# A change to a kernel

A Trainium2 kernel in raw Bass. Each change is traced through the code before it is run; then its result is given, and at the end why.

## The inputs

From the reference program:

~~~python
kernel_name = 'mk_metaformer_d1_conv_nhwc256_r2_977fab'
~~~

The reference program's inputs, by name, type and shape:

~~~text
x: float32 [4, 32, 32, 128]
L0_conv_w_offset: float32 [3, 3, 128, 27]
L0_conv_b_offset: float32 [27]
L0_conv_filt: float32 [128, 128, 3, 3]
L0_ffn_gate_w: float32 [128, 8]
L0_ffn_gate_b: float32 [8]
L0_ffn_W1: float32 [8, 128, 256]
L0_ffn_b1: float32 [8, 256]
L0_ffn_W2: float32 [8, 256, 128]
L0_ffn_b2: float32 [8, 128]
~~~

## The kernel

This version passes the check below. Parts that the changes do not touch are left out, as marked.

~~~python
from contextlib import ExitStack
import concourse.bass as bass
from concourse import mybir
F32 = mybir.dt.float32
BF16 = mybir.dt.bfloat16
I32 = mybir.dt.int32
U32 = mybir.dt.uint32
ALU = mybir.AluOpType
ACT = mybir.ActivationFunctionType
AX_X = mybir.AxisListType.X
P = 128
IMAGES, SIDE = 4, 32
C = 128
TAPS = 9
OFFS = 3 * TAPS
TILE = 4
TILES = SIDE // TILE
BANDS = IMAGES * SIDE // TILE
BPI = BANDS // IMAGES
REACH = 2
HALO = REACH + 1
# ... lines 22 to 27 stand in the diff
PAIRS = (TAPS + 1) // 2
TT = TILE * TILE
UNITS = [512, 512, 128]
GROUPS = [3, 3, 2]
EXPERTS, HID = 8, 256
HALVES = HID // P
BLOCK = 256
SUBS = BLOCK // P
REGION = P * BANDS + BLOCK
BLOCKS = (2 * P * BANDS + EXPERTS * (BLOCK - 1)) // BLOCK
ROW = C + 1
W_UP = HID + HALVES
WROW = W_UP + HALVES * C + C
# ... lines 41 to 43 left out
T_TRI = T_THRESH + P * BANDS // BLOCK
T_BLK = T_TRI + EXPERTS * EXPERTS
# ... lines 46 to 52 stand in the diff
    import numpy as np
    p = np.arange(P)
    dy, dx = (p % TT) // TILE, p % TILE
# ... lines 56 to 95 left out
def program(nc, x_rows, x_tiles, w_offset, b_offset, filt, gate_w, gate_b, experts,
            rel, spread, fold, base, ident, before, table, dest, padding, out):
    with ExitStack() as ctx:
        def sb(name, shape, dt=F32):
            return ctx.enter_context(nc.sbuf_tensor(name, shape, dt))
        def sem(name):
            return ctx.enter_context(nc.semaphore(name))
        xpad = nc.dram_tensor("xpad", [IMAGES, PADDED, PADDED, C], F32, kind="Internal").ap()
        routed = nc.dram_tensor("routed", [EXPERTS * REGION + BLOCK, ROW], F32, kind="Internal").ap()
# ... lines 105 to 108 left out
        fold_sb = sb("fold_sb", [P, OFFS])
        ident_sb = sb("ident_sb", [P, P])
# ... lines 111 to 116 left out
        padding_sb = sb("padding_sb", [P, SUBS, ROW], I32)
        woff_sb = sb("woff_sb", [C, TAPS, 32])
        boff_sb = sb("boff_sb", [P, OFFS])
        filt_sb = sb("filt_sb", [C, TAPS, C])
        gw_sb = sb("gw_sb", [C, EXPERTS])
        gb_sb = sb("gb_sb", [P, EXPERTS])
        w_all = sb("w_all", [P, EXPERTS, WROW])
# ... lines 124 to 145 stand in the diff
        hat = sb("hat", [P, 2, TAPS * HATS])
        rest = sb("rest", [P, 2, TAPS * HATS])
# ... lines 148 to 150 left out
        S = sb("S", [Q, 2, TAPS * P])
        xwin = sb("xwin", [Q, 2, TILES, C])
# ... lines 153 to 163 left out
        over = sb("over", [P, 2 * TAPS])
# ... lines 165 to 207 left out
        res = sb("res", [P, 2, GB, C])
        bank = [ctx.enter_context(nc.psum_tensor(f"bank{n}", [P, 512], F32)) for n in range(8)]
# ... lines 210 to 217 stand in the diff
            "t_psum xn2T_ready l_psum base_free base_loaded idx_ready gathered gsum_ready g_psum samp_slow "
            "route stashed place_psum place_ready placed_ready slot_f_ready slot_ready payload_ready scat_even scat_odd "
            "exp_in exp_out share_step count_psum plan_step plan_ready idle_written pads_written "
            "w_in_0 w_in_1 w_in_2 rows_in_0 rows_in_1 rows_in_2 rowsT_psum rowsT_ready h_psum h_ready y_psum2 y_ready2 to_ready y_done "
            "back_even back_odd sent_0 sent_1 sent_2 res_step stored_even stored_odd"
        ).split():
# ... lines 224 to 226 left out
        def image_view(bank_ap):
            return bank_ap.rearrange("c (r w) -> c r w", w=SIDE)
# ... lines 229 to 231 left out
        def settle(eng):
            eng.sem_inc(s.settled, 1)
# ... lines 234 to 251 left out
        w_arrived = (s.w_in_0, s.w_in_1, s.w_in_2)
        rows_arrived = (s.rows_in_0, s.rows_in_1, s.rows_in_2)
# ... lines 254 to 259 stand in the diff
        def at_least(eng, semaphore, value):
            if not isinstance(value, int) or value > 0:
                eng.wait_ge(semaphore, value)
# ... lines 263 to 303 stand in the diff
            for e in range(EXPERTS):
                row = sp.value_load(pad_row[0:1, e:e + 1], min_val=e * REGION, max_val=e * REGION + P * BANDS)
                sp.dma_start(routed[bass.ds(row, BLOCK), :].rearrange("(j p) w -> p j w", p=P),
                             padding_sb[:, :, :].bitcast(F32)).then_inc(s.pads_written, 16)
            def load_rows(turn, place):
                i, slot, uses = block_at(turn, place)
                row = sp.value_load(blk_i[0:1, i, 0:1], min_val=0, max_val=EXPERTS * REGION)
                at_least(sp, s.rowsT_psum, i - 2)
# ... lines 312 to 314 left out
            sp.wait_ge(s.idle_written, 16)
# ... lines 316 to 343 left out
        @block.gpsimd
# ... lines 345 to 351 stand in the diff
            nc.gpsimd.memset(mask[:, :, :, :], 1.0).then_inc(s.zeroed, 1)
            nc.gpsimd.memset(hat3[:, :, TAPS, :], 0.0).then_inc(s.zeroed, 1)
            nc.gpsimd.memset(every_sb[:, :], 1.0).then_inc(s.zeroed, 1)
            nc.gpsimd.memset(seen[:, 0, :], 0.0).then_inc(s.zeroed, 1)
            pool.wait_ge(s.consts_loaded, 16 * N_CONSTS)
            nc.gpsimd.tensor_copy(spread_sb[:, :, :], spread_f[:, :, :]).then_inc(s.tables_ready, 1)
            nc.gpsimd.tensor_copy(identb_sb[:, :], ident_sb[:, :]).then_inc(s.tables_ready, 1)
            nc.gpsimd.tensor_copy(before_sb[:, :], before_f[:, :]).then_inc(s.tables_ready, 1)
            def distances(b, par):
                o = offs[:, b, 0:2 * TAPS].rearrange("p (yx k one) -> p k yx one", yx=2, one=1)
                d = dist[:, par, :].rearrange("p (k yx j) -> p k yx j", k=TAPS, yx=2)
                r = rel_sb[:, :].rearrange("p (k yx j) -> p k yx j", k=TAPS, yx=2)
                nc.gpsimd.tensor_tensor(d, o.broadcast_to([P, TAPS, 2, WIN]), r, ALU.add
                                        ).then_inc(s.dist_ready, 1)
            def split(b, par):
                h3 = hat3[:, par, 0:TAPS, :].rearrange("p k (part h) -> p part k h", part=PARTS)
                h = hat[:, par, :].rearrange("p (k h) -> p k h", k=TAPS)
                r = rest[:, par, :].rearrange("p (k h) -> p k h", k=TAPS)
                pool.wait_ge(s.hi_ready, b + 1)
                nc.gpsimd.tensor_tensor(r, h, h3[:, 0], ALU.subtract).then_inc(s.pool_step, 1)
                nc.gpsimd.tensor_tensor(h3[:, 1], h, h3[:, 0], ALU.subtract).then_inc(s.pool_step, 1)
                pool.wait_ge(s.pool_step, b * 2 + 2)
                nc.gpsimd.tensor_tensor(h3[:, 2], r, h3[:, 1], ALU.subtract).then_inc(s.hat3_ready, 1)
# ... lines 375 to 384 left out
            def scatter(b, par):
                pool.wait_ge(s.slot_ready, b + 1)
                settle(pool)
                pool.wait_ge(s.payload_ready, b * 2 + 2)
                settle(pool)
                for c2 in range(2):
# ... lines 391 to 396 stand in the diff
                    pool.wait_ge(s.idx_ready, b + 1)
                    settle(pool)
                    for c4 in range(4):
                        for k in range(TAPS):
                            nc.gpsimd.indirect_dma_start(
                                corner[:, c4, k, :], None, xpad.rearrange("m r w c -> (m r w) c"),
                                bass.IndirectOffsetOnAxis(idx[:, c4, k:k + 1], 0)).then_inc(s.gathered, 16)
# ... lines 404 to 407 left out
                with pool.Fori(1, BANDS // 2) as i:
# ... lines 409 to 418 stand in the diff
                    if not known or b + 2 < BANDS:
                        split(b + 2, par)
# ... lines 421 to 424 left out
                    if not known or b + 3 < BANDS:
                        distances(b + 3, 1 - par)
# ... lines 427 to 451 left out
        def _(act):
            def load(dst, src, loaded):
                act.dma_start(dst, src).then_inc(loaded, 16)
            def rows_of(ap, n):
                return ap.rearrange("(one o) -> one o", one=1).broadcast_to([P, n])
            early, late = s.early_loaded, s.consts_loaded
            load(ident_sb[:, :], ident, early)
            act.wait_ge(s.zeroed, 2)
            load(woff_sb[:, :, 0:OFFS], w_offset.rearrange("a b c o -> c (a b) o"), early)
            load(boff_sb[:, :], rows_of(b_offset, OFFS), early)
            load(fold_sb[:, :], fold, early)
            load(rel_sb[:, :], rel, late)
            load(spread_f[:, :, :], spread.rearrange("r (f q) -> r f q", f=4), late)
            load(before_f[:, :], before, late)
            load(table_sb[:, :], table, late)
            load(dest_sb[:, :, :], dest, late)
            load(padding_sb[:, :, :], padding, late)
# ... lines 469 to 501 stand in the diff
                                     hat[:, par, :].rearrange("p (k h) -> p k h", k=TAPS),
                                     ACT.Copy).then_inc(s.hi_ready, 1)
            def evacuate_hatT(b):
                act.wait_ge(s.hatT_psum, b + 1)
                nc.scalar.activation(hatT[:, :, :],
                                     bank4b[0:2 * SLOT, 0:PAIRS * P].rearrange("r (i t) -> r i t", i=PAIRS),
                                     ACT.Copy).then_inc(s.hatT_ready, 1)
            def copy_y(b, par, u):
# ... lines 510 to 512 left out
                nc.scalar.activation(ysp[:, slot, 0:n], bank[slot][0:Q, 0:n], ACT.Copy).then_inc(s.y_ready, 1)
# ... lines 514 to 516 left out
            def evacuate_samples(b, par, g):
                at_least(act, s.e_psum, b - 1)
                act.wait_ge(s.samp_psum, b * 3 + g + 1)
                nc.scalar.activation(
                    sample_view(par, g),
                    bank[5 + (par + g) % 2][:, 0:GROUPS[g] * TAPS * TT].rearrange(
                        "c (t k p) -> c t k p", k=TAPS, p=TT), ACT.Copy).then_inc(s.samp_act, 1)
            def std_band(b, par):
                act.wait_ge(s.mean1_ready, b + 1)
                nc.scalar.activation(sd1[:, par:par + 1], mv1[:, par, 1:2], ACT.Sqrt,
                                     bias=eps_t[:, :]).then_inc(s.std1_ready, 1)
# ... lines 528 to 533 stand in the diff
                    for par in range(2):
                        b = i * 2 + par
                        for k in range(TAPS):
                            act.wait_ge(s.g_psum, b * TAPS + k + 1)
                            nc.scalar.activation(samp[:, par, k, :], bank[k % 2][:, 0:P], ACT.Copy
                                                 ).then_inc(s.samp_slow, 1)
# ... lines 540 to 548 stand in the diff
                    copy_y(b, par, 1)
# ... lines 550 to 552 left out
                    if not known or b + 2 < BANDS:
                        hi_part(b + 2, par)
# ... lines 555 to 572 left out
            def load_weights(turn, place):
# ... lines 574 to 577 left out
                act.dma_start(w_blk[:, slot, :], w_all[:, e, 0:W_UP]).then_inc(w_arrived[slot], 16)
            def evacuate_rows(turn, place):
# ... lines 580 to 582 left out
                nc.scalar.activation(rowsT[:, slot, :], bank[slot][:, 0:BLOCK], ACT.Copy).then_inc(s.rowsT_ready, 1)
            def gelu(turn, place):
                i, slot, uses = block_at(turn, place)
                act.wait_ge(s.h_psum, i + 1)
                at_least(act, s.y_psum2, i - 2)
                for h in range(HALVES):
                    nc.scalar.activation(hid[:, slot, h, :], bank[3 + slot][:, h * BLOCK:(h + 1) * BLOCK], ACT.Gelu,
                                         bias=w_blk[:, slot, HID + h:HID + h + 1]).then_inc(s.h_ready, 1)
            def block_step(turn, place):
                if not is_last(turn, place):
                    evacuate_rows(turn, place + 1)
# ... lines 594 to 599 stand in the diff
            evacuate_rows(0, 0)
            block_loop(act, block_step)
# ... lines 602 to 653 stand in the diff
                                               ALU.mult, ALU.max).then_inc(s.dve_hat, 1)
                dve.wait_ge(s.dve_hat, b * 2 + 1)
                nc.vector.tensor_scalar(tent[:, par, :], tent[:, par, :], -1.0, 0.0, ALU.add, ALU.min
                                        ).then_inc(s.dve_hat, 1)
                dve.wait_ge(s.dve_hat, b * 2 + 2)
                nc.vector.tensor_tensor(
                    hat[:, par, :].rearrange("p (k j) -> p k j", j=WIN),
                    tent[:, par, :].rearrange("p (k j) -> p k j", j=WIN),
                    mask[:, b, :, :].rearrange("p k yx -> p (k yx)").unsqueeze(2).broadcast_to([P, 2 * TAPS, WIN]),
                    ALU.mult).then_inc(s.hat_ready, 1)
            def multiply(b, par, u):
# ... lines 665 to 667 left out
                slot, n, c0 = (par + u) % 2, UNITS[u], sum(UNITS[:u])
                nc.vector.tensor_tensor(S[:, par, c0:c0 + n], ysp[:, slot, 0:n], bank[2 + slot][0:Q, 0:n],
                                        ALU.mult).then_inc(s.S_ready, 1)
# ... lines 671 to 678 left out
            def residual(b, par):
                dve.wait_ge(s.e_psum, b + 1)
                nc.vector.tensor_tensor(x1[:, b, :], x1[:, b, :], bank[7][:, 0:C], ALU.add).then_inc(s.x1_ready, 1)
                dve.wait_ge(s.x1_ready, b + 1)
                settle(dve)
                nc.vector.bn_stats(st1[:, par, :], x1[:, b, :]).then_inc(s.dve_stat, 1)
# ... lines 685 to 687 left out
            def normalise(b, par):
                dve.wait_ge(s.std1_ready, b + 1)
                nc.vector.reciprocal(rs1[:, par:par + 1], sd1[:, par:par + 1]).then_inc(s.dve_rstd, 1)
# ... lines 691 to 693 left out
                nc.vector.tensor_scalar(xn2[:, par, :], x1[:, b, :], mv1[:, par, 0:1], rs1[:, par:par + 1],
                                        ALU.subtract, ALU.mult).then_inc(s.xn2_ready, 1)
# ... lines 696 to 719 left out
            def place_rows(b, par):
                dve.wait_ge(s.place_psum, b + 1)
                nc.vector.tensor_tensor(place[:, :], bank[7][:, 256:256 + EXPERTS],
                                        table_sb[:, T_REGION:T_REGION + EXPERTS], ALU.add).then_inc(s.place_ready, 1)
                dve.wait_ge(s.place_ready, b + 1)
                nc.vector.tensor_tensor(placed[:, :, :], chosen[:, par, :, :],
                                        place[:, :].unsqueeze(1).broadcast_to([P, 2, EXPERTS]), ALU.mult
                                        ).then_inc(s.placed_ready, 1)
                dve.wait_ge(s.placed_ready, b + 1)
                at_least(dve, s.slot_ready, b)
                if not isinstance(b, int) or b >= 2:
                    dve.wait_ge((s.scat_even, s.scat_odd)[par],
                                (b // 2) * 32 if isinstance(b, int) else (b - par) * 16)
# ... lines 733 to 741 stand in the diff
                def gathered_band(b, par):
# ... lines 743 to 779 left out
                    dve.sem_inc(s.base_free, 1)
# ... lines 781 to 785 left out
                dve.sem_inc(s.base_free, 1)
                for b in range(2):
                    gathered_band(b, b)
                with dve.Fori(1, BANDS // 2) as i:
# ... lines 790 to 797 stand in the diff
                    multiply(b, par, 1)
# ... lines 799 to 801 left out
                    if not known or b + 2 < BANDS:
                        hats(b + 2, par)
# ... lines 804 to 864 left out
            nc.vector.tensor_reduce(e_sum[:, :], e_all[:, :, :], AX_X, ALU.add).then_inc(s.share_step, 1)
            dve.wait_ge(s.share_step, 1)
            nc.vector.reciprocal(share[:, 0, :], e_sum[:, :]).then_inc(s.share_step, 1)
            dve.wait_ge(s.share_step, 2)
            nc.vector.tensor_tensor(share[:, 1, :], e_all[:, :, 1], share[:, 0, :], ALU.mult).then_inc(s.share_step, 1)
# ... lines 870 to 877 left out
            def finish(turn, place):
# ... lines 879 to 882 left out
                b2_row = w_all[:, e, WROW - C:].unsqueeze(1).broadcast_to([P, SUBS, C])
                nc.vector.tensor_tensor(y[:, slot, :, :], bank[slot][:, BLOCK:2 * BLOCK].rearrange(
                    "p (j c) -> p j c", c=C), b2_row, ALU.add).then_inc(s.y_ready2, 1)
                dve.wait_ge(s.to_ready, i + 1)
                nc.vector.tensor_copy(to_b[:, slot, :], to_a[:, slot, :]).then_inc(s.y_done, 1)
            def block_step(turn, place):
                if not is_first(turn, place):
# ... lines 890 to 895 stand in the diff
            dve.wait_ge(s.share_step, 3)
            def combine(g, par, first):
                dve.wait_ge((s.back_even, s.back_odd)[par], g * 16 + (32 - 16 * par))
                if not first:
                    dve.wait_ge((s.stored_even, s.stored_odd)[par], g * 8 - 8 * par)
                for j in range(GB):
                    b = g * GB + j
                    nc.vector.scalar_tensor_tensor(res[:, par, j, :], y_back[:, par, 0, j, :], share[:, 0, bass.ds(b, 1)],
                                                   x1[:, b, :], ALU.mult, ALU.add).then_inc(s.res_step, 1)
                dve.wait_ge(s.res_step, g * (2 * GB) + GB)
                for j in range(GB):
                    b = g * GB + j
                    nc.vector.scalar_tensor_tensor(res[:, par, j, :], y_back[:, par, 1, j, :], share[:, 1, bass.ds(b, 1)],
                                                   res[:, par, j, :], ALU.mult, ALU.add).then_inc(s.res_step, 1)
            combine(0, 0, True)
            combine(1, 1, True)
            with dve.Fori(1, BANDS // GB // 2) as i:
                combine(i * 2, 0, False)
                combine(i * 2 + 1, 1, False)
        @block.tensor
# ... lines 916 to 946 stand in the diff
                    pe.wait_ge(s.route, (b - 3) * 6 + 1)
                for i in range(PAIRS):
                    last = nc.tensor.transpose(bank4b[0:2 * SLOT, i * P:(i + 1) * P],
                                               hat3[:, par, 2 * i:2 * i + 2, :].rearrange("p k r -> p (k r)"),
                                               identb_sb[:, :])
                last.then_inc(s.hatT_psum, 1)
# ... lines 953 to 963 left out
            def sample(b, par, loads, g):
                if g == 0:
                    pe.wait_ge(s.S_ready, b * 3 + 3)
                    pe.wait_ge((s.win_even, s.win_odd)[par], loads * (16 * TILES))
# ... lines 968 to 973 left out
                for i in range(GROUPS[g]):
                    t = sum(GROUPS[:g]) + i
                    last = nc.tensor.matmul(bank[5 + (par + g) % 2][:, i * TAPS * TT:(i + 1) * TAPS * TT],
                                            xwin[:, par, t, :], weights[:, t], start=True, stop=True)
                last.then_inc(s.samp_psum, 1)
            FIRST_TAPS = 6
            def project(b, par, taps, order):
# ... lines 981 to 983 left out
                for j in taps:
                    last = nc.tensor.matmul(bank[7][:, 0:C], samp[:, par, j, :], filt_sb[:, order[j], :],
                                            start=(j == 0), stop=(j == TAPS - 1))
                if taps[-1] == TAPS - 1:
                    last.then_inc(s.e_psum, 1)
# ... lines 989 to 991 left out
            def transpose_tokens(b, par):
                pe.wait_ge(s.xn2_ready, b + 1)
                nc.tensor.transpose(bank[4][:, 0:P], xn2[:, par, :], ident_sb[:, :]).then_inc(s.t_psum, 1)
            def gate(b, par):
                pe.wait_ge(s.xn2T_ready, b + 1)
                nc.tensor.matmul(bank[4][:, 0:EXPERTS], xn2T[:, par, :], gw_sb[:, :],
                                 start=True, stop=True).then_inc(s.l_psum, 1)
            def count_places(b, par):
                pe.wait_ge(s.route, b * 6 + 5)
                where = bank[7][:, 256:256 + EXPERTS]
                nc.tensor.matmul(where, before_sb[:, :], both[:, par, :], start=True, stop=False)
                nc.tensor.matmul(where, every_sb[:, :], seen[:, par, :], start=False, stop=True
# ... lines 1004 to 1009 stand in the diff
                    for par in range(2):
                        b = i * 2 + par
                        pe.wait_ge(s.gsum_ready, b + 1)
                        for k in range(TAPS):
                            if k >= 2:
                                pe.wait_ge(s.samp_slow, b * TAPS + k - 1)
                            nc.tensor.transpose(bank[k % 2][:, 0:P], gsum[:, k, :], ident_sb[:, :]
                                                ).then_inc(s.g_psum, 1)
                        pe.wait_ge(s.samp_slow, b * TAPS + TAPS)
                        for j in range(TAPS):
                            last = nc.tensor.matmul(bank[7][:, 0:C], samp[:, par, j, :], filt_sb[:, j, :],
                                                    start=(j == 0), stop=(j == TAPS - 1))
                        last.then_inc(s.e_psum, 1)
                        transpose_tokens(b, par)
# ... lines 1024 to 1030 stand in the diff
                    spread_hats(b, par, 1)
                    if not known or b >= 2:
# ... lines 1033 to 1070 left out
            def transpose_rows(turn, place):
# ... lines 1072 to 1074 left out
                for j in range(SUBS):
                    last = nc.tensor.transpose(bank[slot][:, j * P:(j + 1) * P], rows_in[:, slot, j, 0:C], ident_sb[:, :])
                last.then_inc(s.rowsT_psum, 1)
            def up(turn, place):
# ... lines 1079 to 1082 left out
                for h in range(HALVES):
                    last = nc.tensor.matmul(bank[3 + slot][:, h * BLOCK:(h + 1) * BLOCK],
                                            w_blk[:, slot, h * P:(h + 1) * P], rowsT[:, slot, :], start=True, stop=True)
                last.then_inc(s.h_psum, 1)
            def down(turn, place):
# ... lines 1088 to 1090 left out
                for j in range(SUBS):
                    for h in range(HALVES):
                        last = nc.tensor.matmul(bank[slot][:, BLOCK + j * C:BLOCK + (j + 1) * C],
                                                hid[:, slot, h, j * P:(j + 1) * P],
                                                w_all[:, e, W_UP + h * C:W_UP + (h + 1) * C],
                                                start=(h == 0), stop=(h == HALVES - 1))
                last.then_inc(s.y_psum2, 1)
            def block_step(turn, place):
                up(turn, place)
                if not is_last(turn, place):
                    transpose_rows(turn, place + 1)
# ... lines 1102 to 1107 stand in the diff
           L0_ffn_W1, L0_ffn_b1, L0_ffn_W2, L0_ffn_b2):
    import numpy as np
# ... lines 1110 to 1112 left out
    rows = x.reshape(BANDS, P, C)
    tiles = x.reshape(BANDS, TILE, TILES, TILE, C).transpose(0, 2, 1, 3, 4).reshape(BANDS, P, C)
    w2 = np.asarray(L0_ffn_W2).reshape(EXPERTS, HALVES, P, C).transpose(2, 0, 1, 3)
    experts = np.concatenate([
# ... lines 1117 to 1123 left out
        "x_tiles": tiles,
# ... lines 1125 to 1141 left out
~~~

## The check

Each version is built for the chip and then run in the instruction-level simulator with its race detector on. The run must end, and the outputs must be finite and agree with the reference within bounds. A version can fail by a data race, a semaphore race, a deadlock, NaN or inf, wrong values, a read of memory that it has not written, or a refusal by the build. The simulator fills memory that was never written with NaN and refuses most reads of bytes that still belong to an earlier tile.

## Change 1, to the kernel above

~~~diff
--- before.py
+++ after.py
@@ -22,6 +22,7 @@
 WIN = TILE + 2 * HALO
 Q = WIN * WIN
 PADDED = SIDE + 2 * HALO
+BORDER_ROWS = PADDED - 1
 HATS = 2 * WIN
 PARTS = 3
 SLOT = PARTS * HATS
@@ -46,7 +47,7 @@
 T_BLKROW = T_BLK + BLOCKS
 T_COLS = T_BLKROW + BLOCKS
 LN_C_EPS, LN_T_EPS = 1e-6, 1e-5
-N_CONSTS = 10
+N_CONSTS = 9
 N_CLEARED = 10
 SLOW_LINKS = 55
 def window_constants():
@@ -124,22 +125,21 @@
         eps_c = sb("eps_c", [P, 1])
         eps_t = sb("eps_t", [P, 1])
         ones = sb("ones", [P, 1])
-        zero = sb("zero", [P, HALO * C])
+        zero = sb("zero", [BORDER_ROWS, 2 * HALO * C])
         wide = sb("wide", [P, 4 * TAPS * C])
         x_nat = wide[:, 0:BANDS * C].rearrange("p (b c) -> p b c", c=C)
         x1 = sb("x1", [P, BANDS, C])
-        xnT = sb("xnT", [C, SIDE + 2, SIDE + 2])
+        xnT = sb("xnT", [C, 2, SIDE + 2, SIDE + 2])
         offs = sb("offs", [P, BANDS, OFFS])
         mask = sb("mask", [P, BANDS, TAPS, 2])
         top_all = sb("top_all", [P, BANDS, EXPERTS])
-        xn8 = sb("xn8", [P, BPI, C])
-        st8 = sb("st8", [P, BPI, 6])
-        mv8 = sb("mv8", [P, BPI, 2])
-        sd8 = sb("sd8", [P, BPI])
-        rs8 = sb("rs8", [P, BPI])
+        st8 = sb("st8", [P, BANDS, 6])
+        mv8 = sb("mv8", [P, BANDS, 2])
+        sd8 = sb("sd8", [P, BANDS])
+        rs8 = sb("rs8", [P, BANDS])
         conv_sb = sb("conv_sb", [P, 2, 512])
         near = sb("near", [P, BANDS * 2 * TAPS])
-        near_n = sb("near_n", [P, 1])
+        near_n = sb("near_n", [P, IMAGES])
         far = sb("far", [1, 1], I32)
         dist = sb("dist", [P, 2, TAPS * HATS])
         tent = sb("tent", [P, 2, TAPS * HATS])
@@ -210,8 +210,8 @@
         bank4b = bank[4][:, :].bitcast(BF16)
         S_ = {}
         for name in (
-            "settled tables_ready zeroed border_written x_loaded x1_loaded early_loaded consts_loaded "
-            "fold_free stats8 std8 rstd8 xn8_ready xn_stored xnT_psum xnT_ready conv_psum conv_ready fold_psum "
+            "settled tables_ready zeroed border_written x_in_0 x_in_1 x_in_2 x_in_3 x1_loaded experts_loaded early_loaded consts_loaded "
+            "stats8 std8 rstd8 xn_ready xn_stored_first xn_stored_rest xnT_psum xnT_ready conv_psum conv_ready fold_psum "
             "offs_ready mask_ready near_ready near_psum far_ready dve_stat8 dve_hat dve_stat dve_rstd dve_slow "
             "pool_step dist_ready hat_ready hi_ready hat3_ready hatT_psum hatT_ready y_psum x_psum y_ready S_ready "
             "win_even win_odd samp_psum samp_act samp_dve e_psum x1_ready std1_ready mean1_ready xn2_ready "
@@ -254,6 +254,9 @@
         sent = (s.sent_0, s.sent_1, s.sent_2)
         def expert_of(eng, i):
             return eng.value_load(blk_i[0:1, i, 1:2], min_val=0, max_val=EXPERTS - 1)
+        x_arrived = (s.x_in_0, s.x_in_1, s.x_in_2, s.x_in_3)
+        def image_rows(m):
+            return x_nat[:, m * BPI:(m + 1) * BPI, :]
         def is_far(eng):
             eng.wait_ge(s.far_ready, 1)
             return eng.value_load(far[0:1, 0:1], min_val=0, max_val=1)
@@ -263,41 +266,56 @@
         @block.sync
         def _(sp):
             for m in range(IMAGES):
-                sp.dma_start(x_nat[:, m * BPI:(m + 1) * BPI, :],
-                             x_rows[m * BPI:(m + 1) * BPI].rearrange("b p c -> p b c")).then_inc(s.x_loaded, 16)
-                sp.wait_ge(s.x_loaded, 16 * (m + 1))
+                sp.dma_start(image_rows(m), x_rows[m * BPI:(m + 1) * BPI].rearrange("b p c -> p b c")
+                             ).then_inc(x_arrived[m], 16)
             sp.wait_ge(s.zeroed, 1)
+            flat = xpad.rearrange("m r w c -> (m r w c)")
+            row, edge = PADDED * C, HALO * C
+            rest = HALO * row - edge
             for m in range(IMAGES):
-                for r0 in (0, HALO + SIDE):
-                    sp.dma_start(xpad[m, r0:r0 + HALO, :, :], zero[0:HALO * PADDED, 0:C]).then_inc(s.border_written, 16)
-                for c0 in (0, HALO + SIDE):
-                    sp.dma_start(xpad[m, HALO:HALO + SIDE, c0:c0 + HALO, :],
-                                 zero[0:SIDE, :]).then_inc(s.border_written, 16)
-            with sp.Fori(0, IMAGES) as m:
-                sp.wait_ge(s.xn8_ready, m + 1)
-                for b in range(BPI):
-                    sp.dma_start(xpad[m, HALO + TILE * b:HALO + TILE * (b + 1), HALO:HALO + SIDE, :],
-                                 xn8[:, b, :]).then_inc(s.xn_stored, 16)
-            sp.dma_start(x1[:, :, :], x_tiles.rearrange("b p c -> p b c")).then_inc(s.x1_loaded, 16)
-            sp.wait_ge(s.border_written, 16 * 4 * IMAGES)
-            sp.wait_ge(s.xn_stored, 16 * BANDS)
-            sp.wait_ge(s.consts_loaded, 16 * N_CONSTS)
-            sp.dma_start(routed[EXPERTS * REGION:, :].rearrange("(j p) w -> p j w", p=P),
-                         padding_sb[:, :, :].bitcast(F32)).then_inc(s.idle_written, 16)
+                first = m * PADDED * row + HALO * row - edge
+                sp.dma_start(flat[first:first + (SIDE + 1) * row].rearrange("(r n) -> r n", n=row)[:, 0:2 * edge],
+                             zero[0:SIDE + 1, :]).then_inc(s.border_written, 16)
+            for m in range(IMAGES + 1):
+                lo = max(m * PADDED * row - rest, 0)
+                hi = min(m * PADDED * row + rest, IMAGES * PADDED * row)
+                sp.dma_start(flat[lo:hi].rearrange("(r n) -> r n", r=BORDER_ROWS), zero[:, 0:(hi - lo) // BORDER_ROWS]
+                             ).then_inc(s.border_written, 16)
+            for m in range(IMAGES):
+                sp.wait_ge(s.xn_ready, m + 1)
+                rows = xpad[m, HALO:HALO + SIDE, HALO:HALO + SIDE, :].rearrange("(b r) w c -> r w b c", r=TILE)
+                for r in range(TILE):
+                    sp.dma_start(rows[r], image_rows(m)[SIDE * r:SIDE * (r + 1)]
+                                 ).then_inc(s.xn_stored_first if m == 0 else s.xn_stored_rest, 16)
+            sp.wait_ge(s.border_written, 16 * (2 * IMAGES + 1))
+            sp.wait_ge(s.xn_stored_first, 16 * TILE)
             def load_windows(b, par, image, row):
                 at_least(sp, s.samp_psum, 3 * (b - 1))
                 for t in range(TILES):
                     sp.dma_start(xwin[:, par, t, :], xpad[image, bass.ds(row, WIN), TILE * t:TILE * t + WIN, :]
                                  ).then_inc((s.win_even, s.win_odd)[par], 16)
+            load_windows(0, 0, 0, 0)
+            load_windows(1, 1, 0, TILE)
+            sp.dma_start(x1[:, :, :], x_tiles.rearrange("b p c -> p b c")).then_inc(s.x1_loaded, 16)
+            sp.wait_ge(s.xn_stored_rest, 16 * TILE * (IMAGES - 1))
+            sp.wait_ge(s.consts_loaded, 16 * N_CONSTS)
+            sp.dma_start(routed[EXPERTS * REGION:, :].rearrange("(j p) w -> p j w", p=P),
+                         padding_sb[:, :, :].bitcast(F32)).then_inc(s.idle_written, 16)
+            def load_experts(e):
+                sp.dma_start(w_all[:, bass.ds(e, 2), :], experts[:, bass.ds(e, 2), :]).then_inc(s.experts_loaded, 16)
+            load_experts(0)
             flag = is_far(sp)
             with sp.If(flag):
                 with sp.Fori(0, BANDS) as b:
                     sp.wait_ge(s.base_free, b + 1)
                     sp.dma_start(base_sb[:, :], base[b]).then_inc(s.base_loaded, 16)
+                with sp.Fori(1, IMAGES) as m:
+                    load_experts(m * 2)
             with sp.Else():
-                for b in range(BPI):
+                for b in range(2, BPI):
                     load_windows(b, b % 2, 0, TILE * b)
                 with sp.Fori(1, IMAGES) as m:
+                    load_experts(m * 2)
                     for r in range(BPI):
                         load_windows(m * BPI + r, r % 2, m, TILE * r)
             sp.wait_ge(s.plan_ready, 1)
@@ -345,7 +363,7 @@
         def _(pool):
             nc.gpsimd.memset(zero[:, :], 0.0).then_inc(s.zeroed, 1)
             nc.gpsimd.memset(woff_sb[:, :, :], 0.0).then_inc(s.zeroed, 1)
-            nc.gpsimd.memset(xnT[:, :, :], 0.0).then_inc(s.zeroed, 1)
+            nc.gpsimd.memset(xnT[:, :, :, :], 0.0).then_inc(s.zeroed, 1)
             nc.gpsimd.memset(eps_c[:, :], LN_C_EPS).then_inc(s.zeroed, 1)
             nc.gpsimd.memset(eps_t[:, :], LN_T_EPS).then_inc(s.zeroed, 1)
             nc.gpsimd.memset(ones[:, :], 1.0).then_inc(s.zeroed, 1)
@@ -391,6 +409,12 @@
                     nc.gpsimd.indirect_dma_start(
                         routed, bass.IndirectOffsetOnAxis(slot[:, par, c2:c2 + 1], 0), payload[:, par, c2, :], None
                     ).then_inc((s.scat_even, s.scat_odd)[par], 16)
+            pool.wait_ge(s.offs_ready, 1)
+            distances(0, 0)
+            distances(1, 1)
+            split(0, 0)
+            split(1, 1)
+            pool.wait_ge(s.offs_ready, IMAGES)
             flag = is_far(pool)
             with pool.If(flag):
                 def gather(b, par):
@@ -409,10 +433,6 @@
                     gather(i * 2, 0)
                     gather(i * 2 + 1, 1)
             with pool.Else():
-                distances(0, 0)
-                distances(1, 1)
-                for b in range(2):
-                    split(b, b)
                 distances(2, 0)
                 def step(b, par):
                     known = isinstance(b, int)
@@ -469,33 +489,41 @@
             load(filt_sb[:, :, :], filt, late)
             load(gw_sb[:, :], gate_w, late)
             load(gb_sb[:, :], rows_of(gate_b, EXPERTS), late)
-            load(w_all[:, :, :], experts, late)
             def std_image(m):
                 act.wait_ge(s.stats8, m * BPI + BPI)
-                nc.scalar.activation(sd8[:, :], mv8[:, :, 1], ACT.Sqrt, bias=eps_c[:, :]).then_inc(s.std8, 1)
+                bands = slice(m * BPI, (m + 1) * BPI)
+                nc.scalar.activation(sd8[:, bands], mv8[:, bands, 1], ACT.Sqrt, bias=eps_c[:, :]).then_inc(s.std8, 1)
             def evacuate_xnT(m):
+                at_least(act, s.conv_psum, (m - 1) * 2)
                 for h in range(2):
                     act.wait_ge(s.xnT_psum, m * 2 + h + 1)
-                    nc.scalar.activation(xnT[:, 1 + 16 * h:17 + 16 * h, 1:1 + SIDE], image_view(bank[h][:, :]),
+                    nc.scalar.activation(xnT[:, m % 2, 1 + 16 * h:17 + 16 * h, 1:1 + SIDE], image_view(bank[h][:, :]),
                                          ACT.Copy).then_inc(s.xnT_ready, 1)
-            def evacuate_conv(m):
-                for h in range(2):
-                    act.wait_ge(s.conv_psum, m * 2 + h + 1)
-                    for b in range(4):
-                        nc.scalar.activation(
-                            conv_sb[:, h, b * P:(b + 1) * P].rearrange("g (t dy dx) -> g t dy dx", t=TILES, dy=TILE),
-                            bank[2 + h][:, b * P:(b + 1) * P].rearrange("g (dy t dx) -> g t dy dx", dy=TILE, t=TILES),
-                            ACT.Copy).then_inc(s.conv_ready, 1)
+            def evacuate_conv(m, h):
+                at_least(act, s.fold_psum, m * 2 + h - 1)
+                act.wait_ge(s.conv_psum, m * 2 + h + 1)
+                for b in range(4):
+                    nc.scalar.activation(
+                        conv_sb[:, h, b * P:(b + 1) * P].rearrange("g (t dy dx) -> g t dy dx", t=TILES, dy=TILE),
+                        bank[2 + h][:, b * P:(b + 1) * P].rearrange("g (dy t dx) -> g t dy dx", dy=TILE, t=TILES),
+                        ACT.Copy).then_inc(s.conv_ready, 1)
+            def mask_image(m):
+                act.wait_ge(s.offs_ready, m + 1)
+                bands = slice(m * BPI, (m + 1) * BPI)
+                nc.scalar.activation(mask[:, bands, :, 1], offs[:, bands, 2 * TAPS:], ACT.Sigmoid).then_inc(s.mask_ready, 1)
             act.wait_ge(s.zeroed, N_CLEARED)
             std_image(0)
-            with act.Fori(0, IMAGES - 1) as m:
-                evacuate_xnT(m)
-                std_image(m + 1)
-                evacuate_conv(m)
-            evacuate_xnT(IMAGES - 1)
-            evacuate_conv(IMAGES - 1)
-            act.wait_ge(s.offs_ready, IMAGES)
-            nc.scalar.activation(mask[:, :, :, 1], offs[:, :, 2 * TAPS:], ACT.Sigmoid).then_inc(s.mask_ready, 1)
+            evacuate_xnT(0)
+            std_image(1)
+            for m in range(IMAGES):
+                evacuate_conv(m, 0)
+                if m + 1 < IMAGES:
+                    evacuate_xnT(m + 1)
+                if m + 2 < IMAGES:
+                    std_image(m + 2)
+                evacuate_conv(m, 1)
+                if m == IMAGES - 2:
+                    mask_image(0)
             def hi_part(b, par):
                 act.wait_ge(s.hat_ready, b + 1)
                 nc.scalar.activation(hat3[:, par, 0:TAPS, 0:HATS],
@@ -528,6 +556,11 @@
             def evacuate_tokens(b, par):
                 act.wait_ge(s.t_psum, b + 1)
                 nc.scalar.activation(xn2T[:, par, :], bank[4][:, 0:P], ACT.Copy).then_inc(s.xn2T_ready, 1)
+            hi_part(0, 0)
+            hi_part(1, 1)
+            evacuate_hatT(0)
+            for m in range(1, IMAGES):
+                mask_image(m)
             flag = is_far(act)
             with act.If(flag):
                 with act.Fori(0, BANDS // 2) as i:
@@ -540,9 +573,6 @@
                         std_band(b, par)
                         evacuate_tokens(b, par)
             with act.Else():
-                hi_part(0, 0)
-                hi_part(1, 1)
-                evacuate_hatT(0)
                 def step(b, par):
                     known = isinstance(b, int)
                     copy_y(b, par, 0)
@@ -594,6 +624,7 @@
                 gelu(turn, place)
                 if not isinstance(turn, int) or turn < TURNS - 1:
                     load_weights(turn + 1, place)
+            act.wait_ge(s.experts_loaded, 16 * (EXPERTS // 2))
             act.wait_ge(s.plan_ready, 1)
             for place in range(RING):
                 load_weights(0, place)
@@ -602,52 +633,40 @@
         @block.vector
         def _(dve):
             def stats_image(m):
-                dve.wait_ge(s.x_loaded, m * 16 + 16)
-                settle(dve)
-                for b in range(BPI):
-                    last = nc.vector.bn_stats(st8[:, b, :], x_nat[:, m * BPI + b, :])
+                dve.wait_ge(x_arrived[m], 16)
+                bands = range(m * BPI, (m + 1) * BPI)
+                for b in bands:
+                    last = nc.vector.bn_stats(st8[:, b, :], x_nat[:, b, :])
                 last.then_inc(s.dve_stat8, 1)
                 dve.wait_ge(s.dve_stat8, m + 1)
-                settle(dve)
-                for b in range(BPI):
+                for b in bands:
                     nc.vector.bn_aggr(mv8[:, b, :], st8[:, b, :]).then_inc(s.stats8, 1)
             def normalise_image(m):
+                bands = range(m * BPI, (m + 1) * BPI)
                 dve.wait_ge(s.std8, m + 1)
-                nc.vector.reciprocal(rs8[:, :], sd8[:, :]).then_inc(s.rstd8, 1)
+                nc.vector.reciprocal(rs8[:, bands[0]:bands[-1] + 1], sd8[:, bands[0]:bands[-1] + 1]).then_inc(s.rstd8, 1)
                 dve.wait_ge(s.rstd8, m + 1)
-                at_least(dve, s.xnT_psum, m * 2)
-                at_least(dve, s.xn_stored, m * (16 * BPI))
-                for b in range(BPI):
-                    last = nc.vector.tensor_scalar(xn8[:, b, :], x_nat[:, m * BPI + b, :], mv8[:, b, 0:1],
+                for b in bands:
+                    last = nc.vector.tensor_scalar(x_nat[:, b, :], x_nat[:, b, :], mv8[:, b, 0:1],
                                                    rs8[:, b:b + 1], ALU.subtract, ALU.mult)
-                last.then_inc(s.xn8_ready, 1)
+                last.then_inc(s.xn_ready, 1)
             def offsets_image(m):
-                at_least(dve, s.early_loaded, 16 * 4)
-                dve.wait_ge(s.fold_psum, m + 1)
+                dve.wait_ge(s.fold_psum, m * 2 + 2)
+                bands = slice(m * BPI, (m + 1) * BPI)
                 nc.vector.tensor_tensor(
-                    offs[:, bass.ds(m * BPI, BPI), :], bank[5][:, 0:BPI * OFFS].rearrange("p (b o) -> p b o", o=OFFS),
+                    offs[:, bands, :], bank[5][:, 0:BPI * OFFS].rearrange("p (b o) -> p b o", o=OFFS),
                     boff_sb[:, :].unsqueeze(1).broadcast_to([P, BPI, OFFS]), ALU.add).then_inc(s.offs_ready, 1)
                 dve.wait_ge(s.offs_ready, m + 1)
-                dve.sem_inc(s.fold_free, 1)
-            dve.sem_inc(s.fold_free, 1)
-            stats_image(0)
-            normalise_image(0)
-            with dve.Fori(1, IMAGES) as m:
-                stats_image(m)
-                normalise_image(m)
-                offsets_image(m - 1)
-            offsets_image(IMAGES - 1)
-            dve.wait_ge(s.offs_ready, IMAGES)
-            nc.vector.tensor_tensor(near[:, :].rearrange("p (b o) -> p b o", b=BANDS), offs[:, :, 0:2 * TAPS],
-                                    offs[:, :, 0:2 * TAPS], ALU.mult).then_inc(s.near_ready, 1)
-            dve.wait_ge(s.near_ready, 1)
-            nc.vector.tensor_scalar(near[:, :], near[:, :], float(REACH * REACH), None, ALU.is_le
-                                    ).then_inc(s.near_ready, 1)
-            dve.wait_ge(s.near_ready, 2)
-            nc.vector.tensor_reduce(near_n[:, :], near[:, :], AX_X, ALU.add).then_inc(s.near_ready, 1)
-            dve.wait_ge(s.near_psum, 1)
-            nc.vector.tensor_scalar(far[:, :], bank[6][0:1, 0:1], float(P * BANDS * 2 * TAPS), None,
-                                    ALU.is_lt).then_inc(s.far_ready, 1)
+                n = BPI * 2 * TAPS
+                within = near[:, m * n:(m + 1) * n]
+                o = offs[:, bands, 0:2 * TAPS]
+                nc.vector.tensor_tensor(within.rearrange("p (b o) -> p b o", b=BPI), o, o, ALU.mult
+                                        ).then_inc(s.near_ready, 1)
+                dve.wait_ge(s.near_ready, 3 * m + 1)
+                nc.vector.tensor_scalar(within, within, float(REACH * REACH), None, ALU.is_le
+                                        ).then_inc(s.near_ready, 1)
+                dve.wait_ge(s.near_ready, 3 * m + 2)
+                nc.vector.tensor_reduce(near_n[:, m:m + 1], within, AX_X, ALU.add).then_inc(s.near_ready, 1)
             def hats(b, par):
                 dve.wait_ge(s.dist_ready, b + 1)
                 nc.vector.scalar_tensor_tensor(tent[:, par, :], dist[:, par, :], -1.0, dist[:, par, :],
@@ -733,9 +752,22 @@
                 nc.vector.tensor_reduce(slot_f[:, :], placed[:, :, :], AX_X, ALU.add).then_inc(s.slot_f_ready, 1)
                 dve.wait_ge(s.slot_f_ready, b + 1)
                 nc.vector.tensor_copy(slot[:, par, :], slot_f[:, :]).then_inc(s.slot_ready, 1)
+            for m in range(IMAGES):
+                stats_image(m)
+                normalise_image(m)
+            dve.wait_ge(s.early_loaded, 16 * 4)
+            for m in range(IMAGES - 1):
+                offsets_image(m)
             dve.wait_ge(s.mask_ready, 1)
+            dve.wait_ge(s.zeroed, N_CLEARED)
+            hats(0, 0)
+            hats(1, 1)
+            offsets_image(IMAGES - 1)
+            dve.wait_ge(s.near_psum, 1)
+            nc.vector.tensor_scalar(far[:, :], bank[6][0:1, 0:1], float(P * BANDS * 2 * TAPS), None,
+                                    ALU.is_lt).then_inc(s.far_ready, 1)
+            dve.wait_ge(s.mask_ready, IMAGES)
             dve.wait_ge(s.consts_loaded, 16 * N_CONSTS)
-            dve.wait_ge(s.zeroed, N_CLEARED)
             dve.wait_ge(s.x1_loaded, 16)
             flag = is_far(dve)
             with dve.If(flag):
@@ -790,8 +822,6 @@
                     gathered_band(i * 2, 0)
                     gathered_band(i * 2 + 1, 1)
             with dve.Else():
-                hats(0, 0)
-                hats(1, 1)
                 def step(b, par):
                     known = isinstance(b, int)
                     multiply(b, par, 0)
@@ -890,6 +920,7 @@
                     finish(*previous(turn, place))
                 if not is_last(turn, place):
                     keep_dest(turn, place + 1)
+            dve.wait_ge(s.experts_loaded, 16 * (EXPERTS // 2))
             keep_dest(0, 0)
             block_loop(dve, block_step)
             finish(TURNS - 1, RING - 1)
@@ -916,31 +947,48 @@
         def _(pe):
             pe.wait_ge(s.early_loaded, 16 * 4)
             pe.wait_ge(s.zeroed, N_CLEARED)
-            with pe.Fori(0, IMAGES) as m:
-                pe.wait_ge(s.xn8_ready, m + 1)
+            def transpose_image(m):
+                pe.wait_ge(s.xn_ready, m + 1)
+                at_least(pe, s.xnT_ready, m * 2)
                 for b in range(BPI):
-                    last = nc.tensor.transpose(bank[b // 4][:, (b % 4) * P:(b % 4 + 1) * P], xn8[:, b, :], ident_sb[:, :])
+                    last = nc.tensor.transpose(bank[b // 4][:, (b % 4) * P:(b % 4 + 1) * P],
+                                               x_nat[:, m * BPI + b, :], ident_sb[:, :])
                     if b % 4 == 3:
                         last.then_inc(s.xnT_psum, 1)
+            def convolve(m, h):
                 pe.wait_ge(s.xnT_ready, m * 2 + 2)
-                for h in range(2):
-                    for k in range(TAPS):
-                        g = k % 4
-                        last = nc.tensor.matmul(
-                            bank[2 + h][32 * g:32 * g + 32, :], woff_sb[:, k, :],
-                            xnT[:, 16 * h + k // 3:16 * h + k // 3 + 16, k % 3:k % 3 + SIDE],
-                            start=(k < 4), stop=(k + 4 >= TAPS))
-                    last.then_inc(s.conv_psum, 1)
-                pe.wait_ge(s.fold_free, m + 1)
-                for h in range(2):
-                    pe.wait_ge(s.conv_ready, m * 8 + h * 4 + 4)
-                    for b in range(4):
-                        c0 = (4 * h + b) * OFFS
-                        last = nc.tensor.matmul(bank[5][:, c0:c0 + OFFS], conv_sb[:, h, b * P:(b + 1) * P], fold_sb[:, :], start=True, stop=True)
+                at_least(pe, s.conv_ready, (m * 2 + h - 1) * 4)
+                for k in range(TAPS):
+                    g = k % 4
+                    last = nc.tensor.matmul(
+                        bank[2 + h][32 * g:32 * g + 32, :], woff_sb[:, k, :],
+                        xnT[:, m % 2, 16 * h + k // 3:16 * h + k // 3 + 16, k % 3:k % 3 + SIDE],
+                        start=(k < 4), stop=(k + 4 >= TAPS))
+                last.then_inc(s.conv_psum, 1)
+            def fold_groups(m, h):
+                pe.wait_ge(s.conv_ready, (m * 2 + h + 1) * 4)
+                if h == 0:
+                    at_least(pe, s.offs_ready, m)
+                for b in range(4):
+                    c0 = (4 * h + b) * OFFS
+                    last = nc.tensor.matmul(bank[5][:, c0:c0 + OFFS], conv_sb[:, h, b * P:(b + 1) * P], fold_sb[:, :],
+                                            start=True, stop=True)
                 last.then_inc(s.fold_psum, 1)
-            pe.wait_ge(s.near_ready, 3)
-            nc.tensor.matmul(bank[6][0:1, 0:1], near_n[:, :], ones[:, :], start=True, stop=True
-                             ).then_inc(s.near_psum, 1)
+            transpose_image(0)
+            for m in range(IMAGES):
+                convolve(m, 0)
+                if m > 0:
+                    fold_groups(m - 1, 1)
+                if m + 1 < IMAGES:
+                    transpose_image(m + 1)
+                convolve(m, 1)
+                fold_groups(m, 0)
+            fold_groups(IMAGES - 1, 1)
+            pe.wait_ge(s.near_ready, 3 * IMAGES)
+            for m in range(IMAGES):
+                last = nc.tensor.matmul(bank[6][0:1, 0:1], near_n[:, m:m + 1], ones[:, :],
+                                        start=(m == 0), stop=(m == IMAGES - 1))
+            last.then_inc(s.near_psum, 1)
             def transpose_hats(b, par):
                 pe.wait_ge(s.hat3_ready, b + 1)
                 if not isinstance(b, int) or b >= 3:
@@ -1004,6 +1052,7 @@
                                  ).then_inc(s.place_psum, 1)
             pe.wait_ge(s.consts_loaded, 16 * N_CONSTS)
             pe.wait_ge(s.tables_ready, 3)
+            transpose_hats(0, 0)
             flag = is_far(pe)
             with pe.If(flag):
                 with pe.Fori(0, BANDS // 2) as i:
@@ -1024,7 +1073,6 @@
                         gate(b, par)
                         count_places(b, par)
             with pe.Else():
-                transpose_hats(0, 0)
                 def step(b, par, loads):
                     known = isinstance(b, int)
                     spread_hats(b, par, 0)
@@ -1102,6 +1150,7 @@
                 if not is_first(turn, place):
                     down(*previous(turn, place))
             transpose_rows(0, 0)
+            pe.wait_ge(s.experts_loaded, 16 * (EXPERTS // 2))
             block_loop(pe, block_step)
             down(TURNS - 1, RING - 1)
 def kernel(x, L0_conv_w_offset, L0_conv_b_offset, L0_conv_filt, L0_ffn_gate_w, L0_ffn_gate_b,
~~~

### Trace

1. The hunks in order.
- Constants: `BORDER_ROWS` = 37; `N_CONSTS` 10 to 9.
- SBUF: `zero` is [37, 768], `xnT` gets two slots, `xn8` goes, `st8`/`mv8`/`sd8`/`rs8` cover 32 bands, `near_n` has 4 columns.
- Semaphores: `x_in_0..3`, `experts_loaded`, `xn_ready`, `xn_stored_first/rest` come; `x_loaded`, `fold_free`, `xn8_ready`, `xn_stored` go.
- sync: four x loads in flight, flat border writes, stores from `x_nat`, early windows 0 and 1, pairwise expert loads.
- gpsimd: `distances`/`split` for bands 0, 1 before the branch.
- scalar: skewed order, `mask_image` per image, `hi_part`/`evacuate_hatT(0)` hoisted.
- vector: in-place normalise, per-image near counts, hats hoisted, two `settle` calls dropped.
- tensor: skewed transpose/convolve/fold on banks 0-3 and 5, summed near matmul in bank 6, `transpose_hats(0, 0)` hoisted, waits for experts.

2. Border geometry. PADDED = 38, `row` = 4864, `edge` = 384, `rest` = 14592 - 384 = 14208. The strip starts at row 2, column 35 and takes 768 elements in each of 33 rows: row 2 columns 35-37 with row 3 columns 0-2, up to row 34 columns 35-37 with row 35 columns 0-2. Its slice ends at 36 rows less 384, inside the image. The other writes: m=0 covers [0, 14208), 384 per row of 37; m=2 covers 28416, or 768; m=4 covers the final 14208. Row 35 from column 3 through row 37, and rows 0 to 2 column 34, are covered. No interior byte is touched. There are 4 + 5 = 9 DMAs, and `16 * (2 * IMAGES + 1)` is 144. Closed.

3. Stores. Partition 32r + w of `x_nat` holds pixel row r of a band; `rows[r]` is [w=32, b=8, c], and the source `image_rows(m)[SIDE * r:SIDE * (r + 1)]` is [32, 8, 128]. They match. Four stores count 64 on `xn_stored_first`, twelve count 192 on `xn_stored_rest`; both are awaited in full, as the Trainium skill (DMA: Bandwidth & Descriptors) requires.
Windows 0 and 1 read rows 0-9 and 4-13 of image 0, after the borders and image 0 have landed. Later images write other bytes. The Else range starts at 2, so each band is loaded once. The local `rest` and `row` live in the sync function only; `split` still sees the outer tensor.

4. Can the longer life of `x_nat` clash with `wide`? The full-size use suggested by the shape is `corner`; its declaration is left out. On the gathered path sync waits for `xn_stored_rest` before reading the flag and loading `base_sb`; printed gathers wait for `idx_ready`. The intermediate lines are left out, but the named chain base_loaded, idx_ready, gather fits. On the near path, windows of band 2 onward are issued after the same wait. No printed writer touches `wide` earlier. PE transposes of `x_nat` precede its branch.

5. Input statistics. Each image has its own x semaphore, awaited at 16. `bn_stats` is followed by `dve_stat8` at m + 1, then `bn_aggr`; `stats8` reaches 8(m+1) for `std_image`. Is `settle` needed? It increments `settled`, and no printed wait uses it; the explicit same-engine dependency is still `dve.wait_ge(s.dve_stat8, m + 1)`. The waits here are now plain integers. `tensor_scalar` reads and writes exactly the same bytes, after `rstd8`; no shifted overlap arises. `xn_ready` is on the last of eight instructions in a queue which the skill (PSUM page) calls strict FIFO.

6. The skewed pipeline by hand. PE: T0, c00, T1, c01, f00, c10, f01, T2, c11, f10, c20, f11, T3, c21, f20, c30, f21, c31, f30, f31. ACT: std0, x0, std1, e00, x1, std2, e01, e10, x2, std3, e11, e20, x3, e21, mask0, e30, e31.
- DVE normalises all four images before offsets. Normalise 3 needs std3, which needs x2, T2 and c01. T2 precedes f10, the first fold that waits for `offs_ready` 1. Offsets 0 needs `fold_psum` 2, from f01, which is earlier too. No cycle.
- Middle: f20 waits for `offs_ready` 2, which needs `fold_psum` 4 from f11, before it. e20 waits for `fold_psum` 3, from f10.
- Last: f30 waits for `offs_ready` 3, needing `fold_psum` 6 from f21; f31 brings 8 for offsets 3.

7. Reuse in that pipeline. c(m,h) writes bank 2+h after `conv_ready` 4(2m+h-1): for c11, 8, exactly e01 complete. e(m,h) overwrites `conv_sb[:, h]` after `fold_psum` 2m+h-1: for e20, 3, f10 complete. T(m) takes banks 0/1 after `xnT_ready` 2m. x2 overwrites slot 0 after `conv_psum` 2, both convolutions of image 0. f(m,0) rewrites bank 5 after `offs_ready` m, the prior DVE read. All bank handovers are awaited; no collision.

8. Near test. `near_ready` steps 3m+1, 3m+2, 3m+3, and PE waits for 12. The four matmuls accumulate in one cell, start at m=0 and stop at m=3; the skill (PSUM page) asks for exactly one opening flag per group. The maximum is 73728, exact in fp32. Bank 6 is reused after `near_psum` and `far_ready` are awaited by the parties.

9. Hoisted hats. Pool waits for `offs_ready` 1 and constants, giving `dist_ready` 2. DVE waits for `mask_ready` 1 and `zeroed` 10, runs hats 0 and 1, then offsets 3. ACT did mask 0 before e30, so `mask_ready` 1 does not wait on hats. `hi_part` feeds `split`; `hat3_ready` 1 feeds `transpose_hats(0, 0)`, after `near_ready` 12 from DVE. ACT then evacuates and does masks 1 to 3; DVE waits for 4 only after `near_psum`. Pool's `offs_ready` 4 wait comes after both splits. Does this hang? Every source lies earlier in its own queue; it does not.
`distances(2, 0)` overwrites `dist` slot 0 after `split(0)` waited for `hi_ready`, which follows `hat_ready`. Later hats start after all masks. On the gathered path `transpose_tokens` reuses bank 4 after `xn2_ready`, which follows `std_band`, later on ACT than the evacuation.

10. Counts and experts. Late loads: rel, spread, before, table, dest, padding, filt, gw, gb = 9. Cleared memsets remain 10. Experts: pairs 0, 2, 4, 6 on either branch give 64, the value `16 * (EXPERTS // 2)`. ACT waits before issuing `load_weights`, DVE before `finish`, PE before any `down`; `up` reads `w_blk` behind its own arrival semaphores.

11. Space. `zero` +1536, `xnT` +4624, `xn8` -4096, statistics +960, `near_n` +12: about 3 KiB more per partition. The total cannot be formed from the printed declarations.

12. Weighing. No fault was found. The riskiest new access is the DMA reading `x_nat` while other engines move on; `sp.wait_ge(s.xn_stored_rest, 16 * TILE * (IMAGES - 1))` before the flag and the later windows closes it as far as printed. Next is the fold/offsets coupling, closed by T2 and f01 preceding f10. What remains is unseen aliasing of `wide` and the unseen space total. The forecast is a pass.

Verdict before the run: it passes the check (chance of passing: 84 in 100).

### Result

The version passed the check.

## Why change 1 passed

A near version failed with a data race:

~~~text
RaceCondition: Single-core race (core 0)
READ(w_all) without proper synchronization with prior op WRITE(w_all) that updates experts_loaded to 16, but this READ only waited on experts_loaded >= 0. Both are SDMA packets (numbered per (queue, engine) ring, over the whole run, in the order their producers registered them): prior is packets on HWDGE queue of SP (qSPDynamicHW) engines 0,1,2,3,4,5,6,7,8,9,10,11,12,13,14,15 (#47 on engine 0); current is packets on HWDGE queue of Activation (qActDynamicHW) engines 0,1,2,3,4,5,6,7,8,9,10,11,12,13,14,15 (#13 on engine 0): different DMA queues, and nothing but a waited semaphore orders packets a [cut]
[cut]
~~~

From that version to this one:

~~~diff
--- before.py
+++ after.py
@@ -625,4 +625,5 @@
                 if not isinstance(turn, int) or turn < TURNS - 1:
                     load_weights(turn + 1, place)
+            act.wait_ge(s.experts_loaded, 16 * (EXPERTS // 2))
             act.wait_ge(s.plan_ready, 1)
             for place in range(RING):
@@ -920,4 +921,5 @@
                 if not is_last(turn, place):
                     keep_dest(turn, place + 1)
+            dve.wait_ge(s.experts_loaded, 16 * (EXPERTS // 2))
             keep_dest(0, 0)
             block_loop(dve, block_step)
@@ -1149,4 +1151,5 @@
                     down(*previous(turn, place))
             transpose_rows(0, 0)
+            pe.wait_ge(s.experts_loaded, 16 * (EXPERTS // 2))
             block_loop(pe, block_step)
             down(TURNS - 1, RING - 1)
~~~

The easiest place to break is `w_all`. Its single load on the scalar queue, `load(w_all[:, :, :], experts, late)`, was covered by the constants' count. The change moves it to the sync queue as pairs counted on `experts_loaded`, and lowers `N_CONSTS` to 9, so the old constants wait no longer covers those bytes.

`load_experts` runs for pairs 0, 2, 4 and 6 on either branch: four DMAs, 64 increments. `act.wait_ge(s.experts_loaded, 16 * (EXPERTS // 2))` therefore waits for all four before `load_weights` reads `w_all`. The `dve` and `pe` lines do the same before the reads in `finish` and `down`.

The near version lacks all three waits. Its message names a sync-queue DMA write of `w_all` and an Activation-queue DMA read that waited only for `experts_loaded >= 0`; that read is `act.dma_start(w_blk[:, slot, :], w_all[:, e, 0:W_UP])`. The shown message does not name the vector and tensor reads, and removing those waits alone was not run.

The deciding rule comes from the message and the skill's DMA page: different queues are not ordered, and only the waited full completion count shows that the data has landed.

On a chip. No chip run of this version is shown, and a pass in the simulator leaves that open.

The trace in hindsight. The forecast was right. Step 10 decided it: it recounts the nine late loads, gets 64 from four expert pairs and places each engine's wait before its use of `w_all`. Step 12 ranks the `x_nat` stores and the fold coupling as riskier, but the expert hand-over was closed all the same. Step 4 rested on left-out lines for the aliasing of `wide` and the gathered path; step 11 could not form a space total. The pass settles that the build found space and that the executed path had no reported conflict; the branch not taken remains unproved by the result.

To carry over. When a DMA load moves to another queue and gets a new semaphore, recount the old semaphore's constant and check that every engine reading the buffer, DMA reads included, is ordered behind the new one's full total, by its own wait or through another engine that waited.
